# A change to a kernel

A Trainium2 kernel in raw Bass. Each change is traced through the code before it is run; then its result is given, and at the end why.

## The inputs

The reference program's inputs, by name, type and shape:

~~~text
x: float32 [32, 32, 256]
ctx_1024: float32 [32, 257, 256]
mask_1x1xSxS2_fk1: float32 [1, 1, 32, 257]
L0_xattn_Wq: float32 [256, 256]
L0_xattn_bq: float32 [256]
L0_xattn_Wk: float32 [256, 256]
L0_xattn_bk: float32 [256]
L0_xattn_Wv: float32 [256, 256]
L0_xattn_bv: float32 [256]
L0_xattn_Wo: float32 [256, 256]
L0_xattn_bo: float32 [256]
L0_attn_Wqkv: float32 [256, 768]
L0_attn_conv_w: float32 [256, 16, 4]
L0_attn_conv_b: float32 [256]
L0_attn_null_k: float32 [1, 1, 256]
L0_attn_null_v: float32 [1, 1, 256]
L0_attn_W_out: float32 [256, 256]
L0_attn_b_out: float32 [256]
L0_ffn_router_w: float32 [8, 256]
L0_ffn_w1: float32 [8, 1024, 256]
L0_ffn_b1: float32 [8, 1024]
L0_ffn_w2: float32 [8, 256, 1024]
L0_ffn_b2: float32 [8, 256]
L1_xattn_Wq: float32 [256, 256]
L1_xattn_Wk: float32 [256, 256]
L1_xattn_Wv: float32 [256, 256]
L1_xattn_Wo: float32 [256, 256]
L1_xattn_q_norm_w: float32 [16]
L1_xattn_k_norm_w: float32 [16]
L1_ffn_w_gate: float32 [256, 8]
L1_ffn_w1: float32 [8, 256, 512]
L1_ffn_w3: float32 [8, 256, 512]
L1_ffn_w2: float32 [8, 512, 256]
~~~

## The kernel

This version passes the check below. Parts that the changes do not touch are left out, as marked.

~~~python
from contextlib import ExitStack
import concourse.bass as bass
import numpy as np
from concourse import mybir
F32 = mybir.dt.float32
U32 = mybir.dt.uint32
I32 = mybir.dt.int32
ALU = mybir.AluOpType
ACT = mybir.ActivationFunctionType
AX_X = mybir.AxisListType.X
P = 128
B, T, D = 32, 32, 256
S = 257
NH, HD = 16, 16
KC = D // P
NT = B * T // P
QB = P // T
QS = QB * S
LASTKEY = S - 1
KW2 = LASTKEY // P
# ... lines 21 to 26 left out
NTILE = (TOPK * TOK + E_ * (P - 1)) // P
# ... lines 28 to 32 left out
ROOT_STEPS = 12
# ... lines 34 to 46 left out
HG = 3
# ... lines 48 to 50 left out
def shape_constants():
# ... lines 52 to 69 left out
    def rope(pos, theta):
        freqs = np.float32(theta) ** (-np.arange(0, HD, 2, dtype=np.float32) / np.float32(HD))
        ang = pos.astype(np.float32)[:, None] * freqs[None]
        return np.concatenate([np.cos(ang), np.cos(ang), -np.sin(ang), np.sin(ang)], 1) * HD ** 0.5
# ... lines 74 to 100 left out
def perceiver_block(nc, io, out):
    ctx = ExitStack()
    with ctx:
        def sb(name, shape, dt=F32):
# ... lines 105 to 108 left out
        upper = ctx.enter_context(nc.psum_tensor("upper", [P, 4, 512], F32))
        bank = [lower[:, i, :] for i in range(4)] + [upper[:, i, :] for i in range(4)]
# ... lines 111 to 125 left out
        wo = [sb(f"wo{l}", [P, KC, D]) for l in range(2)]
# ... lines 127 to 132 left out
        ropew = sb("ropew", [P, 2 * HD * (2 + KW2)])
# ... lines 134 to 140 left out
            def take(self, *shape):
                n = int(np.prod(shape))
                v = arena[:, self.at:self.at + n]
                self.at += n
                assert self.at <= 26000, self.at
                if len(shape) == 1:
                    return v
                names = "abcd"[:len(shape)]
                return v.rearrange(f"p ({' '.join(names)}) -> p {' '.join(names)}",
                                   **{m: s for m, s in zip(names, shape)})
# ... lines 151 to 178 left out
        xs = [Signals(sem, f"cross{l}_") for l in range(2)]
        selfs = [Signals(sem, f"self{l}_") for l in range(2)]
        ms = Signals(sem, "experts_")
        OF = [len(range(k, NTILE, EB)) for k in range(EB)]
        ar = Arena()
        ctxb = [ar.take(KC, QS) for _ in range(2)]
# ... lines 185 to 213 stand in the diff
        rowmax = [xsmall[:, 24 + 4 * i:28 + 4 * i] for i in range(2)]
        root_v = sb("root_v", [P, NT * NH])
        root_t = sb("root_t", [P, NT * NH])
        root_y = sb("root_y", [P, NT * NH], I32)
# ... lines 218 to 229 stand in the diff
            pair = (n + c - k2) // 2 if isinstance(n, int) else it + (k + c - k2) // 2
            return n + c, k2, (j + by) % QB, pair
        def there(n):
            return not isinstance(n, int) or 0 <= n < NT
        def batch(n, j):
            return QB * n + j
# ... lines 236 to 240 left out
        ar = Arena()
# ... lines 242 to 256 left out
        ar = Arena()
# ... lines 258 to 263 left out
        ar = Arena()
        HC = (H0 // P, H1 // P)
        EW = (KC * H0 + H0 // P * D, 2 * KC * H1 + H1 // P * D)
# ... lines 267 to 304 left out
        def _(sp):
# ... lines 306 to 336 left out
            def expert_traffic(l):
                q = ms
                base = l * NTILE
# ... lines 340 to 384 left out
        def after(eng, sem, value):
            if not isinstance(value, int) or value > 0:
                eng.wait_ge(sem, value)
        def slots(eng, slot, first, last=None):
# ... lines 389 to 419 left out
        def _(pe):
            mm = nc.tensor.matmul
# ... lines 422 to 431 left out
            def cross(l, early=False):
# ... lines 433 to 440 left out
                def last_keys():
                    for c in range(KC):
                        ins = mm(bank[7][0:B, 0:D], ctxl[:, c, :], wkv[l][:, c, 0:D], start=(c == 0), stop=(c == KC - 1))
                    ins.then_inc(q["lastkeys"], 1)
                def turn_last_keys():
                    pe.wait_ge(q["lastkeys"], 5)
# ... lines 447 to 464 stand in the diff
                        if l == 0:
                            o, a, v = bank[6 + w][:, 0:S], wkv[l][:, c, w * P:w * P + P], ctxb[k2][:, c, j2 * S:j2 * S + S]
                        else:
                            o, a, v = bank[6 + w][:, 0:D], ctxb[k2][:, c, j2 * S + w * P:j2 * S + w * P + P], wkv[l][:, c, 0:D]
                        ins = mm(o, a, v, start=(c == 0), stop=(c == KC - 1))
                    ins.then_inc(q["kw"], 1)
                def turn_keys(n, k, j, it, w):
# ... lines 472 to 484 stand in the diff
                def values(n, k, j, it, w):
# ... lines 486 to 498 stand in the diff
                    ins.then_inc(q["vw"], 1)
                def scores(n, k, j, it):
                    n2, k2, j2, pair = ahead(n, k, j, it, 1)
                    if not there(n2):
                        return
                    b2 = batch(n2, j2)
                    if l == 0:
                        pe.wait_ge(q["kc"], KW2 * b2 + KW2)
# ... lines 507 to 529 left out
                    ins.then_inc(q["turnw"], 1)
                def weigh(n, k, j, it):
                    if not there(n):
                        return
                    b = batch(n, j)
# ... lines 535 to 542 stand in the diff
                            for i in range(4):
                                mm(bank[5][32 * i:32 * i + 32, 64 * c:64 * c + 64],
                                   vb[j % 2][:, w, c * P + 32 * i:c * P + 32 * i + 32], probT[j % 2][:, w, i, 64 * c:64 * c + 64],
                                   start=(w == 0), stop=(w == KW2 - 1))
# ... lines 547 to 575 stand in the diff
                        m, h = divmod(i, 2)
                        pe.wait_ge(ln_copied, 4 * 0 + 2 * h + 2)
                        after(pe, q["qc"], i - 1)
                        for c in range(KC):
                            ins = mm(bank[4 + i % 2][:, :], wq[0][:, c, m * P:m * P + P], xnT[:, c, h * 512:h * 512 + 512],
# ... lines 581 to 586 left out
                elif early:
# ... lines 588 to 591 left out
                    pe.wait_ge(q["lastkeys"], 2)
                    slots(pe, slot, -KEYS_AHEAD[l], 1 - EARLY)
                    return
                else:
# ... lines 596 to 613 left out
                    pe.wait_ge(q["lastkeys"], 7)
# ... lines 615 to 634 left out
            def self_short():
                q = selfs[0]
                def project(i):
                    m, h = ITEMS[i]
                    after(pe, q["prc"], i - 1)
                    for c in range(KC):
                        ins = mm(bank[4 + i % 2][:, :], wqkv[:, c, m * P:m * P + P], xnT[:, c, h * 512:h * 512 + 512],
                                 start=(c == 0), stop=(c == KC - 1))
                    ins.then_inc(q["prw"], 1)
# ... lines 644 to 648 left out
                def values(n):
                    after(pe, q["vbd"], n)
                    after(pe, q["normed"], n - 1)
                    for c in range(KC):
                        ins = nc.tensor.transpose(bank[0][0:KG, c * P:c * P + P], vcT[:, c, n, :, :].rearrange("p r k -> p (r k)"),
                                                  ident)
                    ins.then_inc(q["vrw"], 1)
# ... lines 656 to 662 left out
                def turns(n):
                    pe.wait_ge(q["exp"], n + 1)
                    after(pe, q["ptc"], n)
                    flat = sc[n % 2].rearrange("p h k -> p (h k)")
# ... lines 667 to 670 left out
                def weigh(n):
                    pe.wait_ge(q["ptc"], n + 1)
                    pe.wait_ge(q["vbd"], min(n + 2, NT))
                    for a in range(2 * HG):
                        at, end = HG * HD * a, min(HG * HD * (a + 1), D)
                        ins = mm(bank[0][:, D + at:D + end], scT[n % 2][0:KG, a, :], vbd[n % 2][0:KG, at:end],
                                 start=True, stop=True)
                    ins.then_inc(q["pvw"], 1)
                def turn_back(n):
                    pe.wait_ge(q["normed"], n + 1)
                    after(pe, q["avc"], n)
                    flat = av[n % 2].rearrange("p h d -> p (h d)")
# ... lines 683 to 732 left out
            def self_gram():
# ... lines 734 to 755 left out
                def weigh(n):
                    pe.wait_ge(q["keptv"], 2 * n + 2)
                    pe.wait_ge(q["keptg"], 2 * n + 2)
                    after(pe, q["outc"], n)
                    for r in range(GH):
                        for g in range(4):
                            ins = mm(bank[2][PAD * g:PAD * g + PAD, r * P:r * P + P], xpad[:, n, 4 * r + g, :],
                                     gram[g][n % 2][:, r, :], start=True, stop=True)
                    ins.then_inc(q["pvw"], 1)
# ... lines 765 to 782 left out
            def experts(l, s):
                q = ms
                base = l * NTILE
# ... lines 786 to 815 left out
                def hidden(m, k, it):
                    pe.wait_ge(q["xsc"], base + m + 1)
                    pe.wait_ge(q[f"w{k}"], (32 if l == 0 else 16) * (2 * l * OF[k] + it + 1))
                    for half in range(2):
# ... lines 820 to 823 left out
                        for i in range(4):
                            for c in range(KC):
                                at = c * H0 + (4 * half + i) * P if l == 0 else half * KC * H1 + c * H1 + i * P
# ... lines 827 to 829 left out
                def lower(m, k):
                    pe.wait_ge(q["upc"], 2 * base + (2 if l == 0 else 1) * (m + 1))
                    after(pe, q["dnc"], base + m - 1)
                    for i in range(nh):
                        at = EW[l] - nh * D + i * D
                        ins = mm(bank[4 + k % 2][:, 0:D], eh[k % 2][:, i, :], ew[k][:, at:at + D], start=(i == 0), stop=(i == nh - 1))
                    ins.then_inc(q["dnw"], 1)
                def ahead(by, m, k, it):
                    return m + by, (k + by) % EB, it + (k + by) // EB
# ... lines 839 to 862 left out
        def _(act):
            copy = ACT.Copy
            A = nc.scalar.activation
            def ln_root(s):
                act.wait_ge(ln_var, s + 1)
                A(ln_sd[:, :], ln_ve[:, :], ACT.Sqrt).then_inc(ln_std, 1)
            def ln_copy(s):
                for b in range(4):
                    act.wait_ge(ln_turned, 4 * TURNS[s] + b + 1)
                    A(xnT[:, :, 256 * b:256 * b + 256].rearrange("p c (t q) -> p t c q", t=2),
                      bank[b][:, :].rearrange("p (t c q) -> p t c q", t=2, c=KC), copy).then_inc(ln_copied, 1)
            def cross(l, early=False):
                q = xs[l]
                def last_values():
                    act.wait_ge(q["lvw"], 1)
                    for m in range(KC):
                        raw = bank[6][:, m * B:m * B + B]
                        if l == 0:
                            ins = A(vlast[l][:, m, :], raw, ACT.Identity, bias=vec[:, V_BV + m:V_BV + m + 1])
                        else:
                            ins = A(vlast[l][:, m, :], raw, copy)
# ... lines 884 to 893 stand in the diff
                def squares(n, k, j, it):
                    n2, k2, j2, pair = ahead(n, k, j, it, SUMS_AHEAD)
                    if l == 0 or not there(n2):
                        return
# ... lines 898 to 904 stand in the diff
                        return
                    b2 = batch(n2, j2)
                    act.wait_ge(q["tw"], KW2 * b2 + w + 1)
                    after(act, q["scores"], b2 - 1)
                    A(ktb[j2 % 2][:, :, w * P:w * P + P], bank[6 + w][:, 0:D].rearrange("p (c r) -> p c r", c=KC), copy)\
                        .then_inc(q["tc"], 1)
                def values(n, k, j, it, w):
                    n2, k2, j2, pair = ahead(n, k, j, it, 1)
                    if not there(n2):
                        return
                    b2 = batch(n2, j2)
                    act.wait_ge(q["vw"], KW2 * b2 + w + 1)
                    after(act, q["pvw"], b2 - 1)
                    A(vb[j2 % 2][:, w, :], bank[6 + w][:, 0:D], copy).then_inc(q["vc"], 1)
                def exps(n, k, j, it, half):
                    n2, k2, j2, pair = ahead(n, k, j, it, 1)
                    if not there(n2):
                        return
                    b2 = batch(n2, j2)
                    act.wait_ge(q["negmax"], 2 * b2 + half + 1)
                    if half == 0:
                        after(act, q["turnw"], KW2 * (b2 - 1))
                        after(act, q["share"], b2 - 1)
                    for i in (2 * half, 2 * half + 1):
                        src = prob[j2 % 2][:, i, :] if l == 0 else bank[i][:, 0:S]
                        A(prob[j2 % 2][:, i, :], src, ACT.Exp, bias=negmax[j2 % 2][:, i:i + 1],
                          accum_out=rowsum[j2 % 2][:, i:i + 1]).then_inc(q["probs"], 1)
                def turned(n, k, j, it):
                    if not there(n):
                        return
                    b = batch(n, j)
                    act.wait_ge(q["turnw"], KW2 * b + 1)
                    after(act, q["pvw"], b - 1)
                    A(probT[j % 2][:, 0, :, :].rearrange("p i q -> p (i q)"), bank[4][:, :], copy).then_inc(q["turnc"], 1)
                def shared(n, k, j, it):
                    if not there(n):
                        return
                    b = batch(n, j)
                    act.wait_ge(q["pvw"], b + 1)
# ... lines 944 to 959 stand in the diff
                        act.wait_ge(q["qw"], i + 1)
                        A(qT[:, m, h * 512:h * 512 + 512], bank[4 + i % 2][:, :], ACT.Identity,
                          bias=vec[:, V_BQ + m:V_BQ + m + 1]).then_inc(q["qc"], 1)
                    last_values()
                    slots(act, slot, -KEYS_AHEAD[l])
                elif early:
                    last_values()
                    act.wait_ge(q["lastkeys"], 2)
                    A(lsq[0:B, :], lraw[0:B, :], ACT.Square).then_inc(q["lastkeys"], 1)
                    slots(act, slot, -KEYS_AHEAD[l], 1 - EARLY)
                else:
                    qsq = outT.rearrange("p c n -> p (c n)").rearrange("p (t d) -> p t d", t=NT)
                    for t in range(NT):
                        act.wait_ge(q["qw"], t + 1)
                        A(qsq[:, t, :], bank[4 + t % 2][:, 0:D], ACT.Square)
                        A(xn[:, t, :], bank[4 + t % 2][:, 0:D], copy).then_inc(q["qc"], 1)
                    act.wait_ge(q["lastkeys"], 6)
                    A(klast[:, :, :], bank[5][:, 0:KC * B].rearrange("p (c b) -> p c b", c=KC), copy).then_inc(q["lastkeys"], 1)
                    slots(act, slot, 1 - EARLY, -1)
                    for b in range(4):
                        act.wait_ge(q["qtw"], b + 1)
                        A(qT[:, :, 256 * b:256 * b + 256].rearrange("p c (t q) -> p t c q", t=2),
                          bank[b][:, :].rearrange("p (t c q) -> p t c q", t=2, c=KC), copy).then_inc(q["qtc"], 1)
                    slots(act, slot, -1)
            def fold_output():
                q = selfs[0]
                act.wait_ge(q["wow"], 1)
                A(woT.rearrange("p c d -> p (c d)"), bank[4][:, :], copy).then_inc(q["wfc"], 1)
                for i in range(KC):
                    act.wait_ge(q["wfw"], i + 1)
                    A(wf[:, i, :], bank[5 + i][:, :], copy).then_inc(q["wfc"], 1)
            def self_short():
                q = selfs[0]
                def projected(i):
                    m, h = ITEMS[i]
                    act.wait_ge(q["prw"], i + 1)
                    A((qT, kT, vT)[m // 2][:, m % 2, h * 512:h * 512 + 512], bank[4 + i % 2][:, :], copy).then_inc(q["prc"], 1)
                def compressed(kind, c):
                    act.wait_ge(q["cvw"], KC * kind + c + 1)
# ... lines 999 to 1007 left out
                def exps(n):
                    act.wait_ge(q["sub"], n + 1)
                    v = sc[n % 2][:, 0:NH, :].rearrange("p h k -> p (h k)")
                    A(v, v, ACT.Exp).then_inc(q["exp"], 1)
                def turned(n):
                    act.wait_ge(q["ptw"], n + 1)
                    after(act, q["pvw"], n - 1)
                    A(scT[n % 2].rearrange("p a q -> p (a q)")[0:KG, :],
                      upper[:, 2:4, :].rearrange("p j c -> p (j c)")[0:KG, 0:2 * HG * P], copy).then_inc(q["ptc"], 1)
                def turned_back(n):
                    act.wait_ge(q["avw"], n + 1)
                    after(act, q["aw"], n - 1)
                    A(avT[n % 2].rearrange("p c q -> p (c q)"), bank[1][:, 0:D], copy).then_inc(q["avc"], 1)
# ... lines 1021 to 1042 left out
            def self_gram():
                q = selfs[1]
                def turned(t):
                    if t >= NT:
                        return
                    act.wait_ge(q["turnw"], t + 1)
                    A(xpadT[:, :, t * P:t * P + P], bank[t % 2][:, :].rearrange("p (r q) -> p r q", q=P), copy)\
                        .then_inc(q["turnc"], 1)
                def exps(n, g):
                    if n >= NT:
                        return
                    act.wait_ge(q["sw"], 2 * n + g // 2 + 1)
                    after(act, q["pvw"], n - 1)
                    A(gram[g][n % 2].rearrange("p r q -> p (r q)"), upper[:, g, :], ACT.Exp, scale=HD ** -0.5)\
                        .then_inc(q["exp"], 1)
# ... lines 1058 to 1071 left out
            def experts(l):
                q = ms
                base = l * NTILE
# ... lines 1075 to 1106 left out
        def _(dve):
# ... lines 1108 to 1113 left out
            def ln(s):
# ... lines 1115 to 1124 left out
                V.tensor_scalar(ln_ve[:, :], ln_mv[:, :, 1], 1e-5, None, ALU.add).then_inc(ln_var, 1)
                dve.wait_ge(ln_std, s + 1)
                mine(V.reciprocal(ln_rs[:, :], ln_sd[:, :]))
                for t in range(NT):
                    to, of = xn[:, t, :], x[:, t, :]
                    if s == 4:
                        to, of = xpad[:, t, :, 0:HD], of.rearrange("p (h d) -> p h d", d=HD)
                    V.tensor_scalar(to, of, ln_mv[:, t, 0:1], ln_rs[:, t:t + 1], ALU.subtract, ALU.mult).then_inc(ln_norm, 1)
            def finish(ins, q, t):
                ins.then_inc(x_ready if t == NT - 1 else q, 1)
            def cross(l, early=False):
                q = xs[l]
                def maxima(n, k, j, it):
                    n2, k2, j2, pair = ahead(n, k, j, it, 1)
# ... lines 1139 to 1146 left out
                    for half in range(2):
                        two = slice(2 * half, 2 * half + 2)
                        if l == 0:
# ... lines 1150 to 1154 left out
                            dve.wait_ge(q["masked"], 4 * b2 + 2 * half + 2)
                            V.tensor_scalar(negmax[p][:, two], rowmax[p][:, two], -1.0, None, ALU.mult).then_inc(q["negmax"], 1)
# ... lines 1157 to 1159 left out
                def shares(n, k, j, it):
                    if not there(n):
                        return
                    b, p = batch(n, j), j % 2
                    dve.wait_ge(q["probs"], 4 * b + 4)
                    V.reciprocal(rcp[p], rowsum[p]).then_inc(q["recip"], 1)
                    dve.wait_ge(q["recip"], b + 1)
                    after(dve, q["pvw"], b - 1)
                    V.tensor_tensor(share[p], const[:, C_SAME:C_SAME + 32].unsqueeze(1).to_broadcast([P, 4, 32]),
                                    rcp[p].unsqueeze(2).to_broadcast([P, 4, 32]), ALU.mult).then_inc(q["share"], 1)
                def turned(n, k, j, it):
                    if not there(n):
                        return
                    b = batch(n, j)
                    dve.wait_ge(q["turnw"], KW2 * b + 2)
                    after(dve, q["pvw"], b - 1)
                    V.tensor_copy(probT[j % 2][:, 1, :, :].rearrange("p i q -> p (i q)"), bank[4][:, :]).then_inc(q["turnc"], 1)
                def merge(n, k, j):
# ... lines 1178 to 1182 left out
                     .then_inc(q["merge"], 1)
                    dve.wait_ge(q["merge"], 2 * b + 1)
                    V.tensor_tensor(merged, pairs[:, :, 0, :], pairs[:, :, 1, :], ALU.add).then_inc(q["merge"], 1)
                    dve.wait_ge(q["merge"], 2 * b + 2)
                    V.tensor_tensor(attended[k][:, :, T * j:T * j + T], merged,
                                    vlast[l][:, :, bass.ds(b, 1)].to_broadcast([P, KC, T]), ALU.add).then_inc(q["outc"], 1)
# ... lines 1189 to 1195 stand in the diff
                    ins.then_inc(q["xa"], 1)
# ... lines 1197 to 1262 stand in the diff
                    for t in range(NT):
                        ins = V.tensor_tensor(x[:, t, :], x[:, t, :], bo_bc[:, :], ALU.add)
                    mine(ins)
                    slots(dve, slot, -KEYS_AHEAD[l])
                elif early:
                    dve.wait_ge(q["lastkeys"], 1)
                    V.tensor_copy(lraw[0:B, :], bank[7][0:B, 0:D]).then_inc(q["lastkeys"], 1)
                    dve.wait_ge(q["lastkeys"], 3)
                    mine(V.tensor_reduce(lss[0:B, :], lsq[0:B, :].rearrange("p (h d) -> p h d", d=HD), AX_X, ALU.add))
                    inv_root(lr[0:B, :], lss[0:B, :], NH, mine, B)
                    V.tensor_tensor(lsq[0:B, :].rearrange("p (h d) -> p h d", d=HD), lraw[0:B, :].rearrange("p (h d) -> p h d", d=HD),
                                    lr[0:B, :].unsqueeze(2).to_broadcast([B, NH, HD]), ALU.mult).then_inc(q["lastkeys"], 1)
                    slots(dve, slot, -KEYS_AHEAD[l], 1 - EARLY)
                    return
                else:
# ... lines 1278 to 1280 left out
                    h3 = lambda v: v.rearrange("p (a d) -> p a d", d=HD)
                    bc = lambda v, n: v.unsqueeze(1).to_broadcast([P, NT * NH, n])
# ... lines 1283 to 1290 left out
                    V.tensor_tensor(q0, q1, q2, ALU.add).then_inc(q["qrope"], 1)
# ... lines 1292 to 1294 left out
            def self_short():
                q = selfs[0]
                heads = lambda n: sc[n % 2][:, 0:NH, :]
                def values(n):
                    dve.wait_ge(q["vrw"], n + 1)
                    after(dve, q["pvw"], n - 1)
                    V.tensor_tensor(vbd[n % 2][0:KG, :], bank[0][0:KG, 0:D], const[0:KG, C_HEAD:C_HEAD + D], ALU.mult)\
                     .then_inc(q["vbd"], 1)
# ... lines 1303 to 1317 left out
                def norm(n):
                    dve.wait_ge(q["pvw"], n + 1)
                    after(dve, q["avw"], n - 1)
                    V.tensor_tensor(av[n % 2], bank[0][:, D:2 * D].rearrange("p (h d) -> p h d", d=HD),
                                    srcp[:, :].unsqueeze(2).to_broadcast([P, NH, HD]), ALU.mult).then_inc(q["normed"], 1)
# ... lines 1323 to 1333 left out
                for i in range(4):
                    kind, c = divmod(i, 2)
                    first = (kcT[:, c, :, 0:1] if kind == 0 else
# ... lines 1337 to 1352 left out
            def self_gram():
                q = selfs[1]
                def turned(t):
                    if t >= NT:
                        return
                    dve.wait_ge(q["turnw"], t + 1)
                    V.tensor_copy(xpadT[:, :, t * P:t * P + P], bank[t % 2][:, :].rearrange("p (r q) -> p r q", q=P))\
                     .then_inc(q["turnd"], 1)
# ... lines 1361 to 1383 left out
            def experts(l, s):
                q = ms
                base = l * NTILE
# ... lines 1387 to 1425 left out
                flat = lambda v: v.rearrange("p t e -> p (t e)")
# ... lines 1427 to 1453 left out
                V.tensor_scalar(tile_expert[:, :], tilef[:, :], float(E_ - 1), None, ALU.min).then_inc(routed, 1)
                if l == 0:
# ... lines 1456 to 1458 left out
                    for t in range(NT):
                        dve.wait_ge(q["cwb"], t + 1)
                        V.tensor_tensor(x[:, t, :], x[:, t, :], bank[4 + t % 2][:, 0:D], ALU.add).then_inc(q["cwbc"], 1)
                def turned(m, k):
                    dve.wait_ge(q["xst"], base + m + 1)
                    V.tensor_copy(exT[k % 2].rearrange("p c q -> p (c q)"), bank[0][:, 0:D]).then_inc(q["xsc"], 1)
                def prod(m, k):
                    if l == 1:
                        dve.wait_ge(q["silu"], m + 1)
                        dve.wait_ge(q["upw"], 2 * base + 2 * m + 2)
                        V.tensor_tensor(eh[k % 2][:, 0:nh, :].rearrange("p c q -> p (c q)"), bank[2][:, :], esilu[k % 2],
                                        ALU.mult).then_inc(q["upc"], 1)
                def outputs(m, k, it):
                    after(dve, q[f"ys{k % 2}"], 16 * (l * (OF[k % 2] + OF[k % 2 + 2]) + EB // 2 * it + k // 2))
                    dve.wait_ge(q["dnw"], base + m + 1)
# ... lines 1474 to 1501 left out
                ln(s)
                (lambda: cross(0), self_short, lambda: experts(0, 2),
                 lambda: cross(1), self_gram, lambda: experts(1, 5))[s]()
        @block.gpsimd
        def _(pool):
            G = nc.gpsimd
# ... lines 1508 to 1522 stand in the diff
                        return
# ... lines 1524 to 1532 stand in the diff
                        return
                    b2 = batch(n2, j2)
                    after(pool, q["scores"], b2 - 1)
                    G.tensor_copy(ktb[j2 % 2][:, :, LASTKEY:S], klast[:, :, bass.ds(b2, 1)]).then_inc(q["kl"], 1)
                def differ(n, k, j, it):
                    n2, k2, j2, pair = ahead(n, k, j, it, DIFF_AHEAD[l])
# ... lines 1539 to 1541 left out
                    pool.wait_ge(q[f"ctx{k2}"], 16 * (pair + 1))
                    after(pool, q["vw"], KW2 * (b2 - 2 * QB + 1))
                    of = ctxb[k2][:, :, j2 * S:j2 * S + S]
                    G.tensor_tensor(dctx[k2][:, :, j2, :], of[:, :, 0:LASTKEY],
                                    of[:, :, LASTKEY:S].to_broadcast([P, KC, LASTKEY]), ALU.subtract).then_inc(q["dc"], 1)
                def spread(n, k, c):
                    after(pool, q["scores"], QB * (n - 1))
                    G.tensor_tensor(xq[k][:, c, :, :, :],
# ... lines 1550 to 1552 left out
                                    ALU.mult).then_inc(q["qbd"], 1)
# ... lines 1554 to 1563 left out
                else:
                    pool.wait_ge(normw_loaded, 16)
                    for base, m_, dst in ((C_RQ, 1, 0), (C_RK, KW2 + 1, 32)):
                        which = 0 if base == C_RQ else 1
                        tab = const[:, base:base + 32 * m_].rearrange("p (m k) -> p m k", k=32)
                        o = ropew[:, dst:dst + 32 * m_].rearrange("p (m k) -> p m k", k=32)
                        for a, b, wa in ((0, 16, 0), (16, 24, 8), (24, 32, 0)):
                            wv = normw[:, which, wa:wa + b - a].unsqueeze(1).to_broadcast([P, m_, b - a])
                            ins = G.tensor_tensor(o[:, :, a:b], tab[:, :, a:b], wv, ALU.mult)
                            own.inc(ins)
# ... lines 1574 to 1580 stand in the diff
                    slots(pool, slot, -TURN_AHEAD, 0)
                    pool.wait_ge(q["qtc"], 4)
                for c in range(KC):
                    spread(0, 0, c)
                slots(pool, slot, 0)
            def self_short():
# ... lines 1587 to 1591 left out
                G.memset(mark[:, :], 0.0).then_inc(blanked, 1)
                pool.wait_ge(wa_loaded, 48)
                G.tensor_tensor(bdw.rearrange("p a (h o) -> p a h o", o=HD),
                                cw[:, :, :].unsqueeze(2).to_broadcast([P, KC * CF, 8, HD]),
                                const[:, C_HM1:C_HM1 + 8].unsqueeze(1).unsqueeze(3).to_broadcast([P, KC * CF, 8, HD]),
                                ALU.mult).then_inc(q["bdw"], 1)
# ... lines 1598 to 1606 left out
            def self_gram():
# ... lines 1608 to 1612 left out
                G.memset(mark[:, :], 0.0).then_inc(q["pads"], 1)
                for n in range(NT):
                    for g in (1, 3):
                        pool.wait_ge(q["exp"], 4 * n + g + 1)
                        v = gram[g][n % 2]
                        G.tensor_tensor(v, v, keep.unsqueeze(1).to_broadcast([P, GH, P]), ALU.mult).then_inc(q["keptg"], 1)
            def experts(l, s):
                q = ms
                base = l * NTILE
# ... lines 1622 to 1624 left out
                at = lambda i, t: bass.IndirectOffsetOnAxis(ap=slot[:, i, t:t + 1], axis=0)
# ... lines 1626 to 1678 left out
~~~

## The check

Each version is built for the chip and then run in the instruction-level simulator with its race detector on. The run must end, and the outputs must be finite and agree with the reference within bounds. A version can fail by a data race, a semaphore race, a deadlock, NaN or inf, wrong values, a read of memory that it has not written, or a refusal by the build. The simulator fills memory that was never written with NaN and refuses most reads of bytes that still belong to an earlier tile.

## Change 1, to the kernel above

~~~diff
--- before.py
+++ after.py
@@ -185,29 +185,28 @@
         dctx = [ar.take(KC, QB, LASTKEY) for _ in range(2)]
         ktb = [ar.take(KC, S) for _ in range(2)]
         vb = [ar.take(KW2, D) for _ in range(2)]
-        kraw = [ar.take(KW2, D) for _ in range(QB)]
+        kraw = [[ar.take(KW2, D) for _ in range(QB)] for _ in range(2)]
         ksq = [ar.take(KW2, D) for _ in range(2)]
         kn = [ar.take(KW2, D) for _ in range(2)]
         krope = [ar.take(KW2, D) for _ in range(2)]
-        ka = ar.take(D)
-        kb = ar.take(D)
+        ka = ar.take(KW2, D)
+        kb = ar.take(KW2, D)
         lraw, lsq = ar.take(D), ar.take(D)
         kss = ar.take(2 * KW2, NH)
         kr = ar.take(2 * KW2, NH)
         lss, lr = ar.take(NH), ar.take(NH)
         assert ar.at < 21024
+        probT = [ar.take(KW2, 4, P) for _ in range(2)]
+        parts_of = ar.take(P)
+        assert ar.at < 21536
         ar.at = 21536
         xq = [ar.take(KC, QB, 2, T) for _ in range(2)]
         attended = [ar.take(KC, P) for _ in range(2)]
         prob = [ar.take(4, S) for _ in range(2)]
         share = [ar.take(4, 32) for _ in range(2)]
         xsmall = ar.take(64)
-        ar.at = 18000
-        probT = [ar.take(KW2, 4, P) for _ in range(2)]
         pairs = ar.take(KC, 2, T)
         merged = ar.take(KC, T)
-        parts_of = ar.take(P)
-        assert ar.at < 21024
         negmax = [xsmall[:, 4 * i:4 * i + 4] for i in range(2)]
         rowsum = [xsmall[:, 8 + 4 * i:12 + 4 * i] for i in range(2)]
         rcp = [xsmall[:, 16 + 4 * i:20 + 4 * i] for i in range(2)]
@@ -218,12 +217,11 @@
         qss = root_t
         qr = sb("qr", [P, NT * NH])
         rope_q = ropew[:, 0:32]
-        def rope_k(m):
-            return ropew[:, 32 + 32 * m:64 + 32 * m]
-        KEYS_AHEAD = (2, 6)
-        DIFF_AHEAD = (2, 5)
-        SUMS_AHEAD, NORM_AHEAD, ROPE_AHEAD, TURN_AHEAD = 5, 4, 3, 2
-        EARLY = 3
+        KEYS_AHEAD = (2, 7)
+        DIFF_AHEAD = (2, 6)
+        SUMS_AHEAD, NORM_AHEAD, ROPE_AHEAD, TURN_AHEAD = 6, 4, 3, 2
+        HALF_STEPS = ROOT_STEPS // 2
+        EARLY = 2
         def ahead(n, k, j, it, by):
             c = (j + by) // QB
             k2 = (k + c) % 2
@@ -447,18 +445,23 @@
                     for c in range(KC):
                         ins = nc.tensor.transpose(bank[5][:, c * B:c * B + B], lraw[0:B, c * P:c * P + P], ident[0:B, 0:B])
                     ins.then_inc(q["lastkeys"], 1)
-                def values_before(b, w):
-                    after(pe, q["vc"], KW2 * b + w + 1)
+                def emptied_before(n, k, j, w, kind):
+                    b = batch(n, j)
+                    n2, _, j2, _ = ahead(n, k, j, 0, TURN_AHEAD)
+                    n3, _, j3, _ = ahead(n, k, j, 0, KEYS_AHEAD[l])
+                    if kind == "values" and there(n3):
+                        pe.wait_ge(q["kc"], KW2 * batch(n3, j3) + w + 1)
+                    elif kind != "turned" and l == 1 and there(n2):
+                        pe.wait_ge(q["tc"], KW2 * batch(n2, j2) + w + 1)
+                    elif not isinstance(b, int) or b >= 0:
+                        after(pe, q["vc"], KW2 * b + w + 1)
+                    else:
+                        after(pe, q["kc"], KW2 * (batch(n3, j3) - 1) + w + 1)
                 def keys(n, k, j, it, w):
                     n2, k2, j2, pair = ahead(n, k, j, it, KEYS_AHEAD[l])
                     if not there(n2):
                         return
-                    b, b2 = batch(n, j), batch(n2, j2)
-                    if isinstance(b, int) and b <= 0:
-                        after(pe, q["kc"], KW2 * (b2 - 1) + w + 1)
-                        if l == 1:
-                            after(pe, q["tc"], KW2 * (b - 1 + TURN_AHEAD) + w + 1)
-                    values_before(b, w)
+                    emptied_before(n, k, j, w, "keys")
                     if w == 0:
                         pe.wait_ge(q[f"ctx{k2}"], 16 * (pair + 1))
                     for c in range(KC):
@@ -472,13 +475,8 @@
                     n2, k2, j2, pair = ahead(n, k, j, it, TURN_AHEAD)
                     if not there(n2):
                         return
-                    b, b2 = batch(n, j), batch(n2, j2)
-                    n3, _, j3, _ = ahead(n, k, j, it, KEYS_AHEAD[l])
-                    if there(n3):
-                        pe.wait_ge(q["kc"], KW2 * batch(n3, j3) + w + 1)
-                    else:
-                        values_before(b, w)
-                    pe.wait_ge(q["krope"], KW2 * b2 + w + 1)
+                    emptied_before(n, k, j, w, "turned")
+                    pe.wait_ge(q["krope"], batch(n2, j2) + 1)
                     for c in range(KC):
                         ins = nc.tensor.transpose(bank[6 + w][:, c * P:c * P + P], krope[j2 % 2][:, w, c * P:c * P + P], ident)
                     ins.then_inc(q["tw"], 1)
@@ -486,13 +484,10 @@
                     n2, k2, j2, pair = ahead(n, k, j, it, 1)
                     if not there(n2):
                         return
-                    b, b2 = batch(n, j), batch(n2, j2)
-                    n3, _, j3, _ = ahead(n, k, j, it, KEYS_AHEAD[l] if l == 0 else TURN_AHEAD)
-                    if there(n3):
-                        pe.wait_ge(q["kc" if l == 0 else "tc"], KW2 * batch(n3, j3) + w + 1)
-                    else:
-                        values_before(b, w)
-                    pe.wait_ge(q["dc"], b2 + 1)
+                    emptied_before(n, k, j, w, "values")
+                    if w == 1 and j == 1:
+                        after(pe, q["xa"], n)
+                    pe.wait_ge(q["dc"], batch(n2, j2) + 1)
                     for c in range(KC):
                         ins = mm(bank[6 + w][:, 0:D], dctx[k2][:, c, j2, w * P:w * P + P], wkv[l][:, c, D:2 * D],
                                  start=(c == 0), stop=(c == KC - 1))
@@ -535,8 +530,6 @@
                     pe.wait_ge(q["vc"], KW2 * b + KW2)
                     pe.wait_ge(q["share"], b + 1)
                     after(pe, q["outc"], b)
-                    if j == 1:
-                        after(pe, q["xa"], n)
                     pe.wait_ge(q["turnc"], KW2 * b + 2)
                     for c in range(KC):
                         for w in range(KW2):
@@ -547,29 +540,32 @@
                     for i in range(4):
                         ins = mm(bank[5][32 * i:32 * i + 32, P:2 * P], share[j % 2][:, i, :], ident, start=True, stop=True)
                     ins.then_inc(q["pvw"], 1)
-                def project(n, k, j):
-                    if j != 1 or (isinstance(n, int) and n == 0):
-                        return
-                    output(n - 1, k ^ 1)
                 def output(n, k):
-                    pe.wait_ge(q["outc"], QB * n + QB + (1 if not isinstance(n, int) or n + 1 < NT else 0))
+                    if not isinstance(n, int) or n < NT - 1:
+                        emptied_before(n + 1, k ^ 1, 1, 1, "values")
+                    else:
+                        pe.wait_ge(q["vc"], KW2 * B)
+                    pe.wait_ge(q["outc"], QB * n + QB)
                     for c in range(KC):
-                        ins = mm(bank[5][:, 0:D], attended[k][:, c, :], wo[l][:, c, :], start=(c == 0), stop=(c == KC - 1))
+                        ins = mm(bank[7][:, 0:D], attended[k][:, c, :], wo[l][:, c, :], start=(c == 0), stop=(c == KC - 1))
                     ins.then_inc(q["ow"], 1)
                 def slot(n, k, j, it):
                     turns(n, k, j, it, 0)
+                    if l == 1:
+                        turn_keys(n, k, j, it, 0)
+                        turn_keys(n, k, j, it, 1)
                     scores(n, k, j, it)
-                    if there(n):
-                        project(n, k, j)
                     keys(n, k, j, it, 0)
                     turns(n, k, j, it, 1)
                     keys(n, k, j, it, 1)
-                    if l == 1:
-                        turn_keys(n, k, j, it, 0)
-                        turn_keys(n, k, j, it, 1)
                     values(n, k, j, it, 0)
-                    weigh(n, k, j, it)
-                    values(n, k, j, it, 1)
+                    if j == 1 and there(n) and not (isinstance(n, int) and n == 0):
+                        output(n - 1, k ^ 1)
+                        weigh(n, k, j, it)
+                        values(n, k, j, it, 1)
+                    else:
+                        values(n, k, j, it, 1)
+                        weigh(n, k, j, it)
                 if l == 0:
                     pe.wait_ge(wx_loaded[l], 48)
                     for i in range(4):
@@ -884,10 +880,14 @@
                     ins.then_inc(q["lvc"], 1)
                 def keys(n, k, j, it, w):
                     n2, k2, j2, pair = ahead(n, k, j, it, KEYS_AHEAD[l])
-                    if l == 1 or not there(n2):
+                    if not there(n2):
                         return
                     b2 = batch(n2, j2)
                     act.wait_ge(q["kw"], KW2 * b2 + w + 1)
+                    if l == 1:
+                        after(act, q["kn"], b2 - 2 * QB + 1)
+                        A(kraw[k2][j2][:, w, :], bank[6 + w][:, 0:D], copy).then_inc(q["kc"], 1)
+                        return
                     after(act, q["scores"], b2 - 1)
                     A(ktb[j2 % 2][:, w, :], bank[6 + w][:, 0:S], ACT.Identity, bias=vec[:, V_BK + w:V_BK + w + 1])\
                         .then_inc(q["kc"], 1)
@@ -898,7 +898,7 @@
                     b2 = batch(n2, j2)
                     act.wait_ge(q["kc"], KW2 * b2 + KW2)
                     after(act, q["ss"], b2 - 1)
-                    A(ksq[j2 % 2], kraw[j2], ACT.Square).then_inc(q["sq"], 1)
+                    A(ksq[j2 % 2], kraw[k2][j2], ACT.Square).then_inc(q["sq"], 1)
                 def turned_keys(n, k, j, it, w):
                     n2, k2, j2, pair = ahead(n, k, j, it, TURN_AHEAD)
                     if l == 0 or not there(n2):
@@ -944,16 +944,20 @@
                     A(parts_of, bank[5][:, P:2 * P], copy).then_inc(q["partc"], 1)
                 def slot(n, k, j, it):
                     turned(n, k, j, it)
-                    squares(n, k, j, it)
-                    keys(n, k, j, it, 0)
-                    exps(n, k, j, it, 0)
-                    keys(n, k, j, it, 1)
                     turned_keys(n, k, j, it, 0)
                     turned_keys(n, k, j, it, 1)
+                    exps(n, k, j, it, 0)
+                    keys(n, k, j, it, 0)
+                    keys(n, k, j, it, 1)
                     exps(n, k, j, it, 1)
+                    squares(n, k, j, it)
                     values(n, k, j, it, 0)
-                    shared(n, k, j, it)
-                    values(n, k, j, it, 1)
+                    if j == 1 and there(n) and not (isinstance(n, int) and n == 0):
+                        shared(n, k, j, it)
+                        values(n, k, j, it, 1)
+                    else:
+                        values(n, k, j, it, 1)
+                        shared(n, k, j, it)
                 if l == 0:
                     for i in range(4):
                         m, h = divmod(i, 2)
@@ -1189,7 +1193,7 @@
                 def added(n):
                     dve.wait_ge(q["ow"], n + 1)
                     xv = x.rearrange("p t d -> p (t d)")[:, bass.ds(n * D, D)]
-                    ins = V.tensor_tensor(xv, xv, bank[5][:, 0:D], ALU.add)
+                    ins = V.tensor_tensor(xv, xv, bank[7][:, 0:D], ALU.add)
                     if isinstance(n, int) and n == NT - 1:
                         ins.then_inc(x_ready, 1)
                         return
@@ -1197,66 +1201,60 @@
                     dve.wait_ge(q["xa"], n + 1)
                     V.bn_stats(ln_stats.rearrange("p t s -> p (t s)")[:, bass.ds(n * 6, 6)],
                                x.rearrange("p t d -> p (t d)")[:, bass.ds(n * D, D)])
-                def keys(n, k, j, it, w):
-                    n2, k2, j2, pair = ahead(n, k, j, it, KEYS_AHEAD[l])
-                    if l == 0 or not there(n2):
-                        return
-                    b2 = batch(n2, j2)
-                    dve.wait_ge(q["kw"], KW2 * b2 + w + 1)
-                    V.tensor_copy(kraw[j2][:, w, :], bank[6 + w][:, 0:D]).then_inc(q["kc"], 1)
+                def roots(n2, two, half):
+                    step = iter(range(1 + half * HALF_STEPS, 1 + (half + 1) * HALF_STEPS))
+                    def rooted(ins):
+                        ins.then_inc(q["root"], 1)
+                        dve.wait_ge(q["root"], ROOT_STEPS * (2 * n2 + two) + next(step))
+                    flat = lambda v: v.rearrange("p t h -> p (t h)")
+                    inv_root(flat(kr), flat(kss), 2 * KW2 * NH, rooted, halves=(half,))
                 def norms(n, k, j, it):
                     heads = lambda v: v.rearrange("p (h d) -> p h d", d=HD)
                     n2, k2, j2, pair = ahead(n, k, j, it, SUMS_AHEAD)
                     if there(n2):
                         b2 = batch(n2, j2)
+                        dve.wait_ge(q["sq"], b2 + 1)
                         half = j2 % 2 * KW2
-                        dve.wait_ge(q["sq"], b2 + 1)
-                        if half == 0:
-                            after(dve, q["root"], ROOT_STEPS * (2 * n2 + j2 // 2))
                         V.tensor_reduce(kss[:, half:half + KW2, :].rearrange("p w h -> p (w h)"),
                                         ksq[j2 % 2].rearrange("p w (h d) -> p (w h) d", d=HD), AX_X, ALU.add).then_inc(q["ss"], 1)
-                        if half:
+                        if j2 % 2 == 1:
                             dve.wait_ge(q["ss"], b2 + 1)
-                            step = iter(range(1, ROOT_STEPS + 1))
-                            base = ROOT_STEPS * (2 * n2 + j2 // 2)
-                            def rooted(ins):
-                                ins.then_inc(q["root"], 1)
-                                dve.wait_ge(q["root"], base + next(step))
-                            flat = lambda v: v.rearrange("p t h -> p (t h)")
-                            inv_root(flat(kr), flat(kss), 2 * KW2 * NH, rooted)
+                            roots(n2, j2 // 2, 0)
                     n2, k2, j2, pair = ahead(n, k, j, it, NORM_AHEAD)
                     if there(n2):
                         b2 = batch(n2, j2)
-                        after(dve, q["krope"], KW2 * (b2 - 1))
+                        if j2 % 2 == 0:
+                            roots(n2, j2 // 2, 1)
+                        after(dve, q["krope"], b2 - 1)
                         dve.wait_ge(q["kc"], KW2 * b2 + KW2)
                         V.tensor_tensor(kn[j2 % 2].rearrange("p w (h d) -> p (w h) d", d=HD),
-                                        kraw[j2].rearrange("p w (h d) -> p (w h) d", d=HD),
+                                        kraw[k2][j2].rearrange("p w (h d) -> p (w h) d", d=HD),
                                         kr[:, j2 % 2 * KW2:j2 % 2 * KW2 + KW2, :].rearrange("p w h -> p (w h)").unsqueeze(2)
                                         .to_broadcast([P, KW2 * NH, HD]), ALU.mult).then_inc(q["kn"], 1)
-                def inv_root(dst, src, w, step, r=P):
+                def inv_root(dst, src, w, step, r=P, halves=(0, 1)):
                     v, t = root_v[0:r, 0:w], root_t[0:r, 0:w]
                     yi = root_y[0:r, 0:w]
                     y = yi.bitcast(F32)
-                    step(V.tensor_scalar(v, src, 1e-6 * HD, None, ALU.add))
-                    step(V.tensor_scalar(yi, v.bitcast(I32), 1, None, ALU.logical_shift_right))
-                    step(V.tensor_scalar(yi, yi, -1.0, float(0x5f3759df - 2 ** 31), ALU.mult, ALU.add))
+                    if 0 in halves:
+                        step(V.tensor_scalar(v, src, 1e-6 * HD, None, ALU.add))
+                        step(V.tensor_scalar(yi, v.bitcast(I32), 1, None, ALU.logical_shift_right))
+                        step(V.tensor_scalar(yi, yi, -1.0, float(0x5f3759df - 2 ** 31), ALU.mult, ALU.add))
                     for i in range(3):
-                        step(V.scalar_tensor_tensor(t, v, 0.5, y, ALU.mult, ALU.mult))
-                        step(V.tensor_tensor(t, t, y, ALU.mult))
-                        step(V.scalar_tensor_tensor(dst if i == 2 else y, t, 1.5, y, ALU.subtract, ALU.mult))
+                        if (0 if i == 0 else 1) in halves:
+                            step(V.scalar_tensor_tensor(t, v, 0.5, y, ALU.mult, ALU.mult))
+                            step(V.tensor_tensor(t, t, y, ALU.mult))
+                            step(V.scalar_tensor_tensor(dst if i == 2 else y, t, 1.5, y, ALU.subtract, ALU.mult))
                 def slot(n, k, j, it):
                     n0, k0, j0, _ = ahead(n, k, j, it, -1)
+                    shares(n, k, j, it)
+                    maxima(n, k, j, it)
                     if there(n0):
                         merge(n0, k0, j0)
-                    shares(n, k, j, it)
+                    turned(n, k, j, it)
+                    if l == 1:
+                        norms(n, k, j, it)
                     if j == 1 and there(n) and not (isinstance(n, int) and n == 0):
                         added(n - 1)
-                    maxima(n, k, j, it)
-                    keys(n, k, j, it, 0)
-                    turned(n, k, j, it)
-                    keys(n, k, j, it, 1)
-                    if l == 1:
-                        norms(n, k, j, it)
                 if l == 0:
                     dve.wait_ge(mask_loaded, 16 * (QB + 1))
                     mine(V.tensor_scalar(negmask[:, :], negmask[:, :], -1e9, None, ALU.mult))
@@ -1508,15 +1506,16 @@
             own = Tally(pool_own)
             def cross(l):
                 q = xs[l]
-                def rope(dst, src, r, table, sem_name, base):
-                    h3 = lambda v: v.rearrange("p (h d) -> p h d", d=HD)
-                    bc = lambda v: v[0:r, :].unsqueeze(1).to_broadcast([r, NH, v.shape[-1]])
-                    src3, kb3 = h3(src), h3(kb[0:r, :])
-                    G.tensor_tensor(kb3[:, :, 0:8], src3[:, :, 8:16], bc(table[:, HD:HD + 8]), ALU.mult).then_inc(q["turned"], 1)
-                    G.tensor_tensor(kb3[:, :, 8:16], src3[:, :, 0:8], bc(table[:, HD + 8:2 * HD]), ALU.mult).then_inc(q["turned"], 1)
-                    G.tensor_tensor(h3(ka[0:r, :]), src3, bc(table[:, 0:HD]), ALU.mult).then_inc(q["turned"], 1)
+                def rope(dst, src, r, first, m, sem_name, base):
+                    h4 = lambda v: v.rearrange("p w (h d) -> p w h d", d=HD)
+                    table = ropew[0:r, 32 + 32 * first:32 + 32 * (first + m)].rearrange("p (w k) -> p w k", k=2 * HD)
+                    bc = lambda a, b: table[:, :, a:b].unsqueeze(2).to_broadcast([r, m, NH, b - a])
+                    of, turned, straight = h4(src), h4(kb[0:r, 0:m, :]), h4(ka[0:r, 0:m, :])
+                    G.tensor_tensor(turned[:, :, :, 0:8], of[:, :, :, 8:16], bc(HD, HD + 8), ALU.mult).then_inc(q["turned"], 1)
+                    G.tensor_tensor(turned[:, :, :, 8:16], of[:, :, :, 0:8], bc(HD + 8, 2 * HD), ALU.mult).then_inc(q["turned"], 1)
+                    G.tensor_tensor(straight, of, bc(0, HD), ALU.mult).then_inc(q["turned"], 1)
                     pool.wait_ge(q["turned"], 3 * base + 3)
-                    G.tensor_tensor(dst, ka[0:r, :], kb[0:r, :], ALU.add).then_inc(q[sem_name], 1)
+                    G.tensor_tensor(dst, ka[0:r, 0:m, :], kb[0:r, 0:m, :], ALU.add).then_inc(q[sem_name], 1)
                 def rotate(n, k, j, it):
                     n2, k2, j2, pair = ahead(n, k, j, it, ROPE_AHEAD)
                     if l == 0 or not there(n2):
@@ -1524,9 +1523,8 @@
                     b2 = batch(n2, j2)
                     pool.wait_ge(q["kn"], b2 + 1)
                     after(pool, q["tw"], KW2 * (b2 - 1))
-                    for w in range(KW2):
-                        after(pool, q["krope"], KW2 * b2 + w)
-                        rope(krope[j2 % 2][:, w, :], kn[j2 % 2][:, w, :], P, rope_k(w), "krope", KW2 * b2 + w + 1)
+                    after(pool, q["krope"], b2)
+                    rope(krope[j2 % 2], kn[j2 % 2], P, 0, KW2, "krope", b2 + 1)
                 def last_column(n, k, j, it):
                     n2, k2, j2, pair = ahead(n, k, j, it, TURN_AHEAD)
                     if l == 0 or not there(n2):
@@ -1574,7 +1572,7 @@
                     pool.wait_ge(pool_own, own.n)
                     G.memset(mark[:, :], 0.0).then_inc(q["rw"], 1)
                     pool.wait_ge(q["lastkeys"], 4)
-                    rope(lraw[0:B, :], lsq[0:B, :], B, rope_k(KW2), "lastkeys", 0)
+                    rope(lraw[0:B, :].unsqueeze(1), lsq[0:B, :].unsqueeze(1), B, KW2, 1, "lastkeys", 0)
                     pool.wait_ge(q["lastkeys"], 5)
                     slots(pool, slot, -KEYS_AHEAD[l], -TURN_AHEAD)
                     pool.wait_ge(q["lastkeys"], 7)
~~~

### Trace

1. The diff, in order.
- Arena: `kraw` becomes 2×4 tiles. `ka`, `kb` gain a KW2 axis. `probT` and `parts_of` follow `lr`; `pairs` and `merged` follow `xsmall`.
- Constants: KEYS_AHEAD (2,7), DIFF_AHEAD (2,6), SUMS_AHEAD 6, EARLY 2, new HALF_STEPS. `rope_k` goes.
- PE: `emptied_before` replaces the waits on banks 6 and 7. `krope` now counts batches. The projection goes from bank 5 to bank 7, the `xa` wait moves, and the slot is reordered.
- ACT: it takes over the l=1 key copy (`kc`), with `kraw[k2][j2]` and a reordered slot.
- DVE: `added` reads bank 7, the key copy goes, the root is split in two halves, and the slot is reordered.
- Pool: `rope` handles both w at once.

2. Arena, in fp32 columns. ctxb ends at 4112, dctx 8208, ktb 9236, vb 10260, kraw (8×512) 14356, ksq 15380, kn 16404, krope 17428, ka and kb 18452, lraw and lsq 18964, kss and kr 19092, lss and lr 19124. That is below 21024. probT ends at 21172 and parts_of at 21300, below 21536. From 21536: xq 22560, attended 23072, prob 25128, share 25384, xsmall 25448, pairs 25576, merged 25640, under 26000. Tiles that the early part writes stay under the old 21024 bound. Which other layouts are live beside these columns is in lines left out.

3. Banks 6 and 7 for l=1, slot b. PE order per w is turned (batch b+2), keys (b+7), values (b+1). Must each write wait for the copy of its predecessor?
- Keys wait `tc` ≥ 2(b+2)+w+1: the turned batch just written.
- Values wait `kc` ≥ 2(b+7)+w+1: the keys just written.
- Turned falls to `after(pe, q["vc"], KW2 * b + w + 1)`: batch b, whose values were made in slot b-1.

Start: b=-7 keys ask `kc` ≥ -1 and 0, so no wait; b=-6 asks 1 and 2, the copy of batch 0. At b=-2 turned asks `kc` ≥ 2·4+w+1, the keys of slot -3, and keys then ask `tc` ≥ w+1. At b=-1 turned asks for batch 5's keys; values of batch 0 follow keys of batch 6. At b=0 turned asks `vc` ≥ w+1, correct.
End: at b=25 no keys remain, so values ask `tc` of batch 27. At b=30 there is no turned, so values ask `vc` ≥ 61+w, batch 30. Correct.

4. The same for l=0: keys at b=-1 ask `kc` ≥ w+1; at b≥0 they ask `vc` 2b+w+1; values ask `kc` of b+2. At b=30 they ask `vc` of batch 30. The chain holds.

5. Projection in bank 7. At j=1, n≥1, PE does values 0, `output(n - 1, k ^ 1)`, weigh, values 1. `emptied_before(n, k, 1, 1, "values")` makes output wait for the keys copy. DVE reads in `added(n-1)` and raises `xa` to n; values 1 waits `after(pe, q["xa"], n)`. For n=7, `xa` reaches 7 from added(0..6). The last output waits `vc` ≥ 64. So no overwrite and no two-engine access of bank 7. Dropping `xa` from weigh is safe, since bank 5 no longer holds the projection and weigh still waits `outc`.

6. Does that order deadlock? At j=1 ACT does values 0, shared, values 1, matching PE. `shared` needs `pvw` b+1 from weigh, which PE issues before the `xa` wait. `output` needs `outc` 4n, from merging batch 4n-1 in DVE slot 4n. weigh needs `outc` 4n+1 from the merge in DVE slot 4n+1, ahead of `turned`. `added` follows norms, which need `sq` of b+6; ACT issues those squares before values 0. No wait leads back.

7. Ordinary slot: ACT's first exps need `negmax` of b+1, from DVE maxima, which need PE scores(b+1). PE scores come before keys 0, and PE's first wait on this slot's `kc` is in values 0, later. TK copies need `tw`, issued near the slot's start; `krope` for b+2 came from pool slot b-1, whose `kn` came from DVE slot b-2. DVE `turned` needs the second turn, which follows keys 0, whose `tc` copies precede exps on ACT. Acyclic.

8. `kraw` reuse: keys of b2 wait `kn` ≥ b2-7, so batch b2-8 in the same [k2][j2] was normalised; its squares completed before that, through `sq`, `ss` and the root. `squares` and `norms` take the same k2 and j2 for one batch. PSUM to SBUF by ACT is legal; the Trainium skill's PSUM page allows ScalarE reads of any dtype.

9. Split root. Half 0 has 3+3=6 steps, half 1 has 6, matching `range(1,7)` and `range(7,13)`. Half 0 runs at odd b (batch b+6 odd): -5, -3, -1. Half 1 runs at even b (batch b+4 even): -4, -2, 0. They alternate, so `root_v`, `root_t` and `root_y` carry one pair at a time. Could the query norm, which uses `root_t` as `qss`, fall between halves? With EARLY=2 the early slots are -7..-2 if `last` is exclusive, ending on a finished half 1; the next half 0 is at -1. Each step waits `root`, so the removed guard on `kss` is covered: step 1, its sole reader, completed before the next reduction. `kr` is rewritten only after the previous odd `kn`, with several completed root steps of that one queue between.

10. Early reach: ACT's `slots(act, slot, 1 - EARLY, -1)` now has bounds -1, -1, an empty range if half-open; the helper is left out. Early keys now reach batch 5, needing `ctx1`; the SP issue order of that load is left out. Slot -2 turned needs `krope` ≥ 1 from pool slot -3, which is before the pool's wait for `lastkeys` 7. `last_column(0)` stays behind that wait, so `klast` is written first.

11. Rope: `kn` as [P,2,16,16] and table columns 32..96 give [P,2,16,n]; the last key uses 96..128 of the 128 columns. Three free dims on a GpSimd tensor_tensor stand also in the `bdw` product of this kernel, so the operand form builds. `turned` is 3 for the last key, then 3(b2+1)+3. `ka` and `kb` reuse waits `krope` ≥ b2; for b2=0 the wait on `lastkeys` 5 covers it. DVE `kn` reuse waits `krope` ≥ b2-1, and PE waits batch+1: units agree. `krope` reuse waits `tw` ≥ 2(b2-1). All is in SBUF, which the GPSIMD page requires.

12. `dctx`: differ waits `vw` ≥ 2(b2-7), both halves of batch b2-8, the earlier user of its place. With DIFF_AHEAD 6 that is slot b asking for 2(b-1), already past. `attended[k]`: the merge of batch 4n follows its `pvw`, issued on PE after output(n-2). Closed.

13. Weighing: no fault in the printed lines. The riskiest new access is the projection in bank 7 between keys and values; `after(pe, q["xa"], n)` with the `kc` wait closes it. What remains is unseen: the SP load of `ctx1` for early keys, the empty slot range, and arena neighbours. A hang would be the likeliest failure. The forecast is a pass.

Verdict before the run: it passes the check (chance of passing: 76 in 100).

### Result

The version passed the check. It also gave the right result on a Trainium2 chip.

## Why change 1 passed

A near version failed with a data race:

~~~text
PsumBankConflict: PSUM bank conflict (core 0): PE WRITE(upper) and the earlier Activation READ(upper) both use PSUM bank 7, partitions 0-31, and nothing orders them: the earlier instruction is Activation instruction #968 and engine PE is only synchronized with Activation instructions through #967.
Prior Instruction I-8001 : ACT Activation wait:S[cross1_scores]>=26 out=[dt.float32@arena_set+8850:[[26000, 128], [257, 2], [1, 128]]] in=[dt.float32@upper_set+1536:[[2048, 128], [1, 256]], 0, 1, 0] func=ActivationFunctionType.Copy  update:S[cross1_tc]++1
[cut]
~~~

From that version to this one:

~~~diff
--- before.py
+++ after.py
@@ -222,5 +222,5 @@
         SUMS_AHEAD, NORM_AHEAD, ROPE_AHEAD, TURN_AHEAD = 6, 4, 3, 2
         HALF_STEPS = ROOT_STEPS // 2
-        EARLY = 3
+        EARLY = 2
         def ahead(n, k, j, it, by):
             c = (j + by) // QB
@@ -543,9 +543,5 @@
                 def output(n, k):
                     if not isinstance(n, int) or n < NT - 1:
-                        n2, _, j2, _ = ahead(n + 1, k ^ 1, 1, 0, KEYS_AHEAD[l])
-                        if there(n2):
-                            pe.wait_ge(q["kc"], KW2 * batch(n2, j2) + KW2)
-                        else:
-                            pe.wait_ge(q["vc"], KW2 * (batch(n + 1, 1) + 1))
+                        emptied_before(n + 1, k ^ 1, 1, 1, "values")
                     else:
                         pe.wait_ge(q["vc"], KW2 * B)
~~~

The place that could most easily have broken is the projection's new home in bank 7. At j=1 the PE order is turned keys, keys, values 0, `output`, so `output` must wait for ACT's read of whatever was last put in bank 7. `emptied_before(n + 1, k ^ 1, 1, 1, "values")` picks that read: `kc` while batch b+7 exists, otherwise `tc` of b+2 for l=1.

The near version's `else` branch waited `vc` instead. In its message, `scores` ≥ 26 comes from `after(act, q["scores"], b2 - 1)`, so the copy is of batch 27. Offset 1536 in `upper` is bank 7, so w=1. That is slot b=25, where b+7=32 lies past the last batch, 31. Its `output(5)` asked `vc` ≥ 52, the copy of batch 25, which the turned keys had already followed. Values 0 waits `tc` ≥ 55, likely #967; nothing waited for 56. The version that passed asks `tc` ≥ 2·27+1+1 = 56. At b=29 it asks 64 where the near one asked 60.

The rule is in the message, and the Trainium skill's PSUM page agrees: two engines on one bank and quadrant must be ordered. The kernel before the change projected into bank 5, so this pair did not arise. The EARLY line plays no part in this pair.

The trace in hindsight. The forecast was right, but the deciding step 5 names the wrong wait for the last groups. It says `emptied_before` "makes output wait for the keys copy". That is true for b=5 to 21 at j=1; at b=1 no `output` is issued. At l=1, b=25 and 29, no keys remain and the wait is `tc` ≥ 56 and 64. Step 13 repeats it with "the `kc` wait closes it". Step 3 had found the `tc` wait at b=25 for values but did not carry it to `output`. Step 10 rested on left-out lines for the `ctx1` load and the slot range, and step 2 for arena neighbours; the result settles these for the check.

To carry over. When a matmul output moves into a PSUM bank shared by several producers, find the last reader of that bank at each use, including the final trips where a look-ahead producer drops out, and check that the waits before the matmul cover that reader.
